# A change to a kernel

A Trainium2 kernel in raw Bass. Each change is traced through the code before it is run; then its result is given, and at the end why.

## The inputs

From the reference program:

~~~python
kernel_name = 'mk_conv_preact_d4_conv_nchw256_3a5a90'
~~~

The reference program's inputs, by name, type and shape:

~~~text
x: float32 [2, 256, 56, 56]
L0_conv_qkv_w: float32 [768, 256]
L0_conv_qkv_b: float32 [768]
L0_conv_proj_w: float32 [256, 256]
L0_conv_proj_b: float32 [256]
L0_conv_relative_bias: float32 [169, 8]
L1_conv_kernel: float32 [4, 4]
L2_conv_cfc: float32 [256, 2]
L2_conv_theta_w: float32 [128, 256]
L2_conv_theta_b: float32 [128]
L2_conv_phi_w: float32 [128, 256]
L2_conv_phi_b: float32 [128]
L2_conv_g_w: float32 [128, 256]
L2_conv_g_b: float32 [128]
L2_conv_out_w: float32 [256, 128]
L2_conv_out_b: float32 [256]
L3_conv_Wq: float32 [128, 256]
L3_conv_Wk: float32 [128, 256]
L3_conv_Wv: float32 [128, 256]
L3_conv_Wo: float32 [256, 128]
L3_conv_base_w: float32 [1, 1]
L3_conv_spline_w: float32 [1, 1, 8]
L3_conv_spline_scaler: float32 [1, 1]
~~~

## The kernel

This version passes the check below. Parts that the changes do not touch are left out, as marked.

~~~python
from contextlib import ExitStack, contextmanager
import numpy as np
import concourse.bass as bass
from concourse import mybir
F32 = mybir.dt.float32
ALU = mybir.AluOpType
ACT = mybir.ActivationFunctionType
AX = mybir.AxisListType
P = 128
B = 2
HALVES = 2
UNITS = B * HALVES
IMG = 56
L = IMG * IMG
CHUNK = 8 * IMG
CHUNKS = L // CHUNK
GN_EPS = 1e-5
WS = 7
# ... lines 19 to 22 left out
TILE = 2 * IMG
# ... lines 24 to 26 left out
WIN = 4
COLS = (WS + 1) * WS * WIN
# ... lines 29 to 34 left out
ONEHOT_OFF = 147
# ... lines 36 to 43 left out
HALF = L // 2
SUB = HALF // 4
# ... lines 46 to 100 left out
def conv_preact_kernel(nc, x, qkv_w, qkv_b, proj_w, proj_b, rel_bias, fir, cfc, theta_w, theta_b,
                       phi_w, phi_b, g_w, g_b, out_w, out_b, wq3, wk3, wv3, wo3, base_w, spline_w,
                       spline_scaler, mask_dram, spline_m, out):
    with ExitStack() as ctx:
        def sb(name, shape):
            return ctx.enter_context(nc.sbuf_tensor(name, shape, F32))
        m = OnChip()
        m.X = sb("X", [P, UNITS, L])
# ... lines 109 to 137 left out
def opening(nc, m, a, bias_dram):
    with ExitStack() as st:
        sem = st.enter_context(signals(nc, "load"))
        wnat = st.enter_context(nc.sbuf_tensor("wnat", [P, W_BLOCKS, P], F32))
        turned = [st.enter_context(nc.psum_tensor(f"turned{i}", [P, 4, P], F32)) for i in range(2)]
        sb = lambda name, shape: st.enter_context(nc.sbuf_tensor(name, shape, F32))
# ... lines 144 to 155 left out
        laid_out, copied, stored = sem("bias_laid_out"), sem("bias_rows_copied"), sem("bias_rows_stored")
        blocks0 = ((0, P), (P, BIAS_ROWS - P))
        QKV_GROUPS = 3
        with nc.Block() as block:
# ... lines 160 to 203 left out
            def _(pool):
# ... lines 205 to 209 left out
                g3 = m.group[:, :].rearrange("p (g c) -> p g c", c=8)
# ... lines 211 to 222 left out
            def _(pe):
# ... lines 224 to 235 left out
                for k, (u0, nu) in enumerate(blocks0):
                    def place(s):
                        return m.onehot[:, ONEHOT_OFF + u0 + s:ONEHOT_OFF + u0 + s + nu]
                    for dy in range(WS):
                        for w in range(WIN):
                            at = (dy * WIN + w) * HEADS0
                            pe.matmul(rp[k][0:nu, at:at + HEADS0], place(6 * dy - KEYS * w), m.rb[:, 3, 3, :], start=True, stop=True)
                    for w in range(WIN):
                        for side in range(2):
                            at = (WS * WIN + w * 6 + 3 * side) * HEADS0
# ... lines 246 to 298 left out
        sb = lambda name, shape: st.enter_context(nc.sbuf_tensor(name + tag, shape, F32))
# ... lines 300 to 349 left out
def attention0(nc, m, b, mask_dram, bias_dram):
    scale = float(HD0) ** -0.5
# ... lines 352 to 361 left out
def project_queries0(nc, m, b, xn, Q, O, qb, scale):
    with ExitStack() as st:
# ... lines 364 to 366 left out
        with nc.Block() as block:
# ... lines 368 to 391 left out
            def _(act):
# ... lines 393 to 396 left out
                for n in range(HALVES * CHUNKS):
                    k, o = n // HALVES, n % HALVES
                    act.wait_ge(q_made, n + 1)
                    placed = [None]
# ... lines 401 to 419 left out
def row_pairs0(nc, m, b, xn, Q, O, mask_dram, bias_dram):
    with ExitStack() as st:
        sem = st.enter_context(signals(nc, f"a0_{b}"))
        sb = lambda name, shape: st.enter_context(nc.sbuf_tensor(f"{name}_{b}", shape, F32))
        ps = lambda name, shape: st.enter_context(nc.psum_tensor(f"{name}_{b}", shape, F32))
# ... lines 425 to 430 left out
        bias = [sb(f"bias{r}", [TILE, 4, HALVES, COLS]) for r in range(2)]
        A = [sb(f"A{r}", [TILE, 4, HALVES, COLS]) for r in range(2)]
        kvp = [ps(f"kvp{r}", [P, 512]) for r in range(2)]
        scp = ps("scp", [P, 4, 512])
# ... lines 435 to 454 left out
        with nc.Block() as block:
# ... lines 456 to 465 left out
            def _(act):
                def stage(eng, t, r, turn):
                    eng.wait_ge(kv_made, t + 1)
                    eng.activation(xt[r][:, :, :], xn[:, :, bass.ds(TILE * t, TILE)], ACT.Copy).then_inc(xt_ready, 1)
                    eng.wait_ge(tables_loaded[r], 48 * (turn + 1))
                    eng.wait_ge(scores_added, t + 1)
                    for h in range(4):
                        for f in range(HALVES):
                            dst = bias[r][:, h, f, 0:WS * WS * WIN].rearrange("p (y x w) -> p y x w", y=WS, x=WS)
                            src = rows[r][:, 0:WS * WIN * HEADS0].rearrange("p (y w e) -> p y w e", y=WS, w=WIN)[:, :, :, 4 * f + h]
                            eng.activation(dst, src.unsqueeze(2).to_broadcast([TILE, WS, WS, WIN]), ACT.Copy)
                    for f in range(HALVES):
                        for w in range(WIN):
                            dst = bias[r][:, :, f, WS * WS * WIN:].rearrange("p h (x w) -> p h x w", w=WIN)[:, :, 1:WS, w]
                            at = WS * WIN * HEADS0 + w * 6 * HEADS0
                            src = rows[r][:, at:at + 6 * HEADS0].rearrange("p (s e) -> p e s", e=HEADS0)[:, 4 * f:4 * f + 4, :]
                            last = eng.activation(dst, src, ACT.Copy)
                    last.then_inc(bias_ready, 1)
# ... lines 484 to 487 left out
                def stage(eng, t, r, turn):
                    eng.wait_ge(scores_added, t + 1)
                    for f in range(HALVES):
                        eng.tensor_copy(fixed_cols(qt[r][:, f, :]), block_cols(Q[:, f, :], t)).then_inc(qt_ready, 1)
# ... lines 492 to 501 left out
            def _(pe):
# ... lines 503 to 521 left out
                def back(eng, t, r, turn):
# ... lines 523 to 533 left out
            def _(dve):
                def front(eng, t, r, turn):
# ... lines 536 to 541 left out
                    eng.tensor_tensor(A[r][:, :, :, :].rearrange("p h f c -> p h (f c)"), scp[0:TILE, :, 0:HALVES * COLS],
                                      bias[r][:, :, :, :].rearrange("p h f c -> p h (f c)"), ALU.add).then_inc(scores_added, 1)
                def back(eng, t, r, turn):
# ... lines 545 to 549 left out
                dve.sem_inc(kv_ready, 6)
                dve.sem_inc(scores_added, 2)
                dve.sem_inc(o_added, HALVES)
                dve.sem_inc(bias_ready, 2)
                ramp(dve, front, back)
                dve.wait_ge(o_added, HALVES * (TILES + 1))
def border0(nc, m, b, xn, Q, O):
    with ExitStack() as st:
        sem = st.enter_context(signals(nc, f"a0_{b}"))
        sb = lambda name, shape: st.enter_context(nc.sbuf_tensor(f"{name}_{b}", shape, F32))
        ps = lambda name, shape: st.enter_context(nc.psum_tensor(f"{name}_{b}", shape, F32))
# ... lines 561 to 585 left out
        def keys(s, i):
            at = [pixel(s, n) for n in range(len(steps[s]))]
# ... lines 588 to 593 left out
        with nc.Block() as block:
# ... lines 595 to 605 left out
            def _(act):
# ... lines 607 to 621 left out
                def place(s):
                    nq, j = queries(s), steps[s][0]
                    at = CORNER0 + nq * j if corner(s) else PAIR0 + 6 + nq * j
                    act.wait_ge(o_made, s + 1)
                    act.activation(O[:, :, at:at + nq * len(steps[s])], o_bank(s).rearrange("p f w q -> p f (w q)"), ACT.Copy).then_inc(o_placed, 1)
# ... lines 627 to 635 left out
            def _(pe):
                for side in range(2):
                    at = ONEHOT_OFF - (IMG - 1) * side
# ... lines 639 to 645 left out
                def keys_values(s):
# ... lines 647 to 654 left out
                    for n in range(len(steps[s])):
                        at = pixel(s, n)
# ... lines 657 to 660 left out
                def scores(s):
# ... lines 662 to 667 left out
                    for n, j in enumerate(steps[s]):
                        for f in range(HALVES):
                            at = slot(s, n) * width(s)
# ... lines 671 to 694 left out
            def _(dve):
# ... lines 696 to 709 left out
                def add_bias(s):
                    n = len(steps[s])
                    dve.wait_ge(s_made, s + 1)
                    if corner(s):
# ... lines 714 to 716 left out
                        dve.sem_inc(s_taken, 1)
                        return
                    a = ae[s % 2][:, 0:n, :, 0:24]
                    dve.tensor_tensor(a.rearrange("p w f (h q) -> p (w f) h q", q=6), s_bank(s).rearrange("p w f (h q) -> p (w f) h q", q=6),
                                      emask[:, :, :].rearrange("p s q -> p (s q)").unsqueeze(1).unsqueeze(1).to_broadcast([PAIR_W, n * HALVES, 4, 6]),
                                      ALU.mult).then_inc(s_taken, 1)
# ... lines 723 to 730 left out
def project_out0(nc, m, b, O):
    with ExitStack() as st:
# ... lines 733 to 737 left out
        with nc.Block() as block:
# ... lines 739 to 748 left out
            def _(dve):
                for n in range(2 * len(spans)):
                    f, k = n % 2, n // 2
                    dve.wait_ge(y_made, n + 1)
                    X = m.X[:, HALVES * b + f, :]
# ... lines 754 to 773 left out
def blur1(nc, m):
# ... lines 775 to 779 left out
    with ExitStack() as st:
# ... lines 781 to 786 left out
        with nc.Block() as block:
# ... lines 788 to 792 left out
            def _(act):
                for u in range(UNITS):
# ... lines 795 to 797 left out
                    act.activation(pad[u % 2][:, PAD:PAD + IMG, PAD:PAD + IMG], m.X[:, u, :].rearrange("p (r c) -> p r c", c=IMG),
                                   ACT.Identity, bias=m.nbias[:, u:u + 1], scale=m.rstd[:, u:u + 1]).then_inc(padded, 1)
# ... lines 800 to 812 left out
            def _(dve):
                for j, (a, b) in enumerate(places[:TAPS_PE]):
                    t = tap(a, b)
                    dve.tensor_scalar(diag[j][:, :], m.ident[:, :], m.fir[:, t:t + 1], None, ALU.mult).then_inc(diag_ready, 1)
                done = 0
                for u in range(UNITS):
                    img = m.X[:, u, :].rearrange("p (r c) -> p r c", c=IMG)
                    dve.wait_ge(padded, u + 1)
                    for a, b in places[TAPS_PE:]:
                        if done:
                            dve.wait_ge(tapped, done)
                        dve.scalar_tensor_tensor(img, pad[u % 2][:, a:a + IMG, b:b + IMG], m.fir[:, tap(a, b):tap(a, b) + 1], img,
                                                 ALU.mult, ALU.add).then_inc(tapped, 1)
                        done += 1
                    dve.wait_ge(tapped, done)
                    for k in range(CHUNKS):
                        dve.wait_ge(pe_summed, CHUNKS * u + k + 1)
                        X = m.X[:, u, CHUNK * k:CHUNK * (k + 1)]
                        dve.tensor_tensor(X, X, sums[k][:, 0:CHUNK], ALU.add).then_inc(added, 1)
# ... lines 832 to 865 left out
def channel_gate2(nc, m, gate_scale, gate_bias):
    with ExitStack() as st:
        sb = lambda name: st.enter_context(nc.sbuf_tensor(name, [P, UNITS], F32))
        mean, scaled, std, z, ez, r2, z0 = (sb("cg_" + n) for n in ("mean", "scaled", "std", "z", "ez", "r2", "z0"))
        sem = st.enter_context(signals(nc, "gate"))
# ... lines 871 to 875 left out
        with nc.Block() as block:
            @block.vector
            def _(dve):
                done = [0]
                def link(ins):
                    done[0] += 1
                    ins.then_inc(chain, 1)
# ... lines 883 to 886 left out
                link(dve.tensor_tensor(scaled[:, :], m.mv[:, :, 1], r2[:, :], ALU.mult))
                dve.tensor_scalar(scaled[:, :], scaled[:, :], float(L) / (L - 1), 1e-5, ALU.mult, ALU.add).then_inc(var_ready, 1)
                link(dve.tensor_tensor(units(z0), units(mean), both(0), ALU.mult))
                dve.wait_ge(std_ready, 1)
                link(dve.tensor_tensor(units(z), units(std), both(1), ALU.mult))
# ... lines 892 to 895 left out
                link(dve.tensor_tensor(gate_scale[:, :], m.rstd[:, :], z0[:, :], ALU.mult))
                link(dve.tensor_tensor(gate_bias[:, :], m.nbias[:, :], z0[:, :], ALU.mult))
            @block.scalar
            def _(act):
# ... lines 900 to 902 left out
                act.activation(ez[:, :], z[:, :], ACT.Exp, scale=-1.0).then_inc(exp_ready, 1)
def project2(nc, m, b, theta, phi, gT, gate_scale, gate_bias):
    with ExitStack() as st:
        pp = [st.enter_context(nc.psum_tensor(f"pp{i}_{b}", [P, 512], F32)) for i in range(8)]
# ... lines 907 to 910 left out
        with nc.Block() as block:
            @block.gpsimd
            def _(pool):
                pool.wait_ge(gated, HALVES)
                pool.memset(gT[0:P - TAIL2, KEY_TILES2 - 1, :], 0.0).then_inc(with_s, 1)
                for f in range(HALVES):
                    X = m.X[:, HALVES * b + f, :]
                    pool.tensor_tensor(X, X, s[:, f, :], ALU.add).then_inc(with_s, 1)
                pool.wait_ge(with_s, HALVES + 1)
            @block.vector
            def _(dve):
                for f in range(HALVES):
                    u = HALVES * b + f
                    dve.tensor_scalar(s[:, f, :], m.X[:, u, :], gate_scale[:, u:u + 1], gate_bias[:, u:u + 1], ALU.mult, ALU.add).then_inc(gated, 1)
# ... lines 925 to 931 left out
            def _(act):
                for k in range(CHUNKS):
                    for j, dst in enumerate((theta, phi)):
                        act.wait_ge(made, 3 * k + j + 1)
                        act.activation(dst[:, CHUNK * k:CHUNK * (k + 1)], pp[(3 * k + j) % 8][:, 0:CHUNK], ACT.Identity, bias=m.bias2[:, j:j + 1]).then_inc(kept_a, 1)
                act.wait_ge(kept_a, 2 * CHUNKS)
            @block.tensor
            def _(pe):
                pe.wait_ge(gated, HALVES)
                for n in range(JOBS):
# ... lines 942 to 948 left out
                    bank = pp[n % 8]
                    if j < 2:
                        for i in range(HALVES):
                            mm = pe.matmul(bank[:, 0:CHUNK], m.WT[:, (W_THETA, W_PHI)[j] + i, :], s[:, i, CHUNK * k:CHUNK * (k + 1)],
                                           start=(i == 0), stop=(i == 1))
                    else:
                        for q in range(4 if k < CHUNKS - 1 else 1):
                            at = min(P * (4 * k + q), L - P)
                            for i in range(HALVES):
                                mm = pe.matmul(bank[:, P * q:P * (q + 1)], s[:, i, at:at + P], m.WT[:, W_G + i, :],
                                               start=(i == 0), stop=(i == 1))
                    mm.then_inc(made, 1)
def softmax2(nc, m, b, theta, phi, gT, nl):
# ... lines 962 to 965 left out
    halves = lambda u: 1 if isinstance(u, int) and u == LAST else 2
# ... lines 967 to 969 left out
    with ExitStack() as st:
        sem = st.enter_context(signals(nc, f"a2_{b}"))
        sb = lambda name, shape: st.enter_context(nc.sbuf_tensor(f"a2_{name}_{b}", shape, F32))
        ps = lambda name, shape: st.enter_context(nc.psum_tensor(f"a2_{name}_{b}", shape, F32))
# ... lines 974 to 979 left out
        gmax = [sb(f"gmax{r}", [P, 2, 4]) for r in range(2)]
        rmax = [sb(f"rmax{r}", [P, 2]) for r in range(2)]
        nmax = [sb(f"nmax{r}", [P, 2]) for r in range(2)]
        rsum = [sb(f"rsum{r}", [P, 2]) for r in range(2)]
        rinv = [sb(f"rinv{r}", [P, 2]) for r in range(2)]
        scp = [ps(f"scores{i}", [P, 2, 512]) for i in range(2)]
        tp = [ps(f"turned{i}", [P, 2, PAIR2]) for i in range(2)]
        op = [ps(f"op{r}", [P, 2, PAIR2]) for r in range(2)]
        q_ready, s_made, s_copied, max_step, max_ready, exp_done, turned, copied_v, copied_a, pv_done, inv_ready, ones_set, spread_kept, share_made, shares_spread, o_placed = (
            sem(n) for n in ("q_ready", "s_made", "s_copied", "max_step", "max_ready", "exp_done", "turned", "copied_v", "copied_a", "pv_done", "inv_ready", "ones_set", "spread_kept", "share_made", "shares_spread", "o_placed"))
        def copied(c, u):
            return (copied_v, ON_V * (u + 1) + c // 2 + 1) if c % 2 else (copied_a, ON_A * (u + 1) + c // 2 + 1)
        def copy_chunk(eng, copy, u, r, c, done):
            ring, tiles, cols = (c + r) % 2, len(tiles_of(c)), queries_of(u)
            eng.wait_ge(turned, CH * u + c + 2 * CH + 1)
            eng.wait_ge(pv_done, CH * u + c + CH - 1)
            copy(probT[ring][:, 0:tiles, 0:cols], tp[ring][:, 0:tiles, 0:cols]).then_inc(done, 1)
        with nc.Block() as block:
# ... lines 998 to 1008 left out
            def _(pe):
                def scores(eng, u, r):
                    eng.wait_ge(q_ready, u + 1)
                    for h in range(halves(u)):
                        for g in range(4):
                            eng.wait_ge(s_copied, 8 * u + 4 * h + g + 1)
                            for j in range(2):
                                at = SUB2 * (2 * g + j)
                                mm = eng.matmul(scp[g % 2][:, j, 0:SUB2], q[r][:, P * h:P * (h + 1)], phi[:, at:at + SUB2], start=True, stop=True)
                            mm.then_inc(s_made, 1)
                def values(eng, u, r):
                    eng.wait_ge(exp_done, 2 * u + halves(u))
                    for c in range(CH + 1):
                        if c < CH:
                            eng.wait_ge(*(copied(c - 2, u) if c >= 2 else copied(c + CH - 2, u - 1)))
# ... lines 1024 to 1026 left out
                            mm.then_inc(turned, 1)
                        if c == 1:
                            eng.wait_ge(o_placed, u + 1)
                        if c >= 1:
                            cols = queries_of(u)
                            eng.wait_ge(*copied(c - 1, u))
# ... lines 1033 to 1041 left out
                pe.sem_inc(s_made, 16)
                pe.sem_inc(turned, 2 * CH)
                pe.sem_inc(pv_done, CH)
# ... lines 1045 to 1047 left out
            def _(dve):
                def row_max(eng, u, r):
                    eng.wait_ge(turned, CH * (u + 1))
                    for h in range(halves(u)):
                        for g in range(4):
                            eng.wait_ge(s_made, 8 * u + 4 * h + g + 17)
                            eng.tensor_scalar(prob[r][h][:, 2 * SUB2 * g:2 * SUB2 * (g + 1)].rearrange("p (j c) -> p j c", j=2), scp[g % 2][:, :, 0:SUB2],
                                              1.0, None, ALU.mult, ALU.max, accum_out=gmax[r][:, h, g:g + 1]).then_inc(s_copied, 1)
                        eng.wait_ge(s_copied, 8 * u + 4 * h + 6)
                        eng.tensor_reduce(rmax[r][:, h:h + 1], gmax[r][:, h, :], AX.X, ALU.max).then_inc(max_step, 1)
                        eng.wait_ge(max_step, 2 * u + h + 1)
                        eng.tensor_scalar(nmax[r][:, h:h + 1], rmax[r][:, h:h + 1], -1.0, None, ALU.mult).then_inc(max_ready, 1)
                def normalise(eng, u, r):
# ... lines 1061 to 1064 left out
                    for h in range(halves(u)):
                        eng.tensor_scalar(share[r][:, h, :], m.ident[:, :], rinv[r][:, h:h + 1], None, ALU.mult).then_inc(share_made, 1)
                def keep_spread(eng, u, r):
# ... lines 1068 to 1072 left out
                    eng.tensor_tensor(place, op[r][:, 0, 0:cols], spread[:, 0:cols], ALU.mult).then_inc(o_placed, 1)
                dve.sem_inc(s_copied, 2)
                dve.sem_inc(copied_v, ON_V)
                dve.sem_inc(o_placed, 2)
                pipeline(dve, TURNS2, [(row_max, 0), (keep_spread, 2), (normalise, 1)])
                dve.wait_ge(o_placed, TURNS2 + 2)
            @block.scalar
            def _(act):
# ... lines 1081 to 1083 left out
                def exponent(eng, u, r):
                    for h in range(halves(u)):
                        eng.wait_ge(max_ready, 2 * u + h + 1)
                        eng.activation(prob[r][h][:, :], prob[r][h][:, :], ACT.Exp, bias=nmax[r][:, h:h + 1],
                                       accum_out=rsum[r][:, h:h + 1]).then_inc(exp_done, 1)
                act.sem_inc(copied_a, ON_A)
                pipeline(act, TURNS2, [(copies, 1), (exponent, 0)])
                act.wait_ge(exp_done, 2 * TURNS2 - 1)
def project_out2(nc, m, b, nl):
    with ExitStack() as st:
# ... lines 1094 to 1096 left out
        with nc.Block() as block:
# ... lines 1098 to 1105 left out
            def _(dve):
                for n in range(HALVES * CHUNKS):
                    f, k = n // CHUNKS, n % CHUNKS
                    dve.wait_ge(made, n + 1)
                    X = m.X[:, HALVES * b + f, CHUNK * k:CHUNK * (k + 1)]
                    dve.scalar_tensor_tensor(X, yp[n % 8][:, 0:CHUNK], m.bias2[:, 2 + f:3 + f], X, ALU.add, ALU.add).then_inc(added, 1)
# ... lines 1112 to 1115 left out
BLOCKS3 = PAIRS3 * TILES3
# ... lines 1117 to 1126 left out
def pipeline_pairs(eng, stages):
    lags = max(lag for _, lag in stages)
    def edge(k):
        for fn, lag in stages:
            if 0 <= k - lag < BLOCKS3:
# ... lines 1132 to 1134 left out
    for p in range(PAIRS3):
        first = TILES3 * p
        for k in range(first, first + head):
            edge(k)
        with eng.Fori(0, turns) as i:
            for k in (first + head, first + head + 1):
                for fn, lag in stages:
                    fn(eng, 2 * i + (k - lag), (k - lag) % 2, p)
        for k in range(first + head + 2 * turns, first + TILES3):
            edge(k)
    for k in range(BLOCKS3, BLOCKS3 + lags):
# ... lines 1146 to 1163 left out
def spline_constants3(nc, m, k):
    c = k.c
    with ExitStack() as st:
# ... lines 1167 to 1170 left out
        with nc.Block() as block:
            @block.vector
            def _(dve):
                done = [0]
                def link(ins):
                    done[0] += 1
                    ins.then_inc(chain, 1)
                    dve.wait_ge(chain, done[0])
                link(dve.tensor_scalar(scaled[:, :], m.coef[:, :], m.scaler[:, :], None, ALU.mult))
                link(dve.tensor_tensor(prod[:, :, :], m.smat[:, :, :], scaled[:, :].unsqueeze(1).to_broadcast([P, 8, 8]), ALU.mult))
                link(dve.tensor_reduce(c[:, :], prod[:, :, :], AX.X, ALU.add))
                link(dve.tensor_scalar(k.half_base[:, :], m.basew[:, :], 0.5, None, ALU.mult))
                link(dve.tensor_tensor(k.linear[:, :], c[:, 2:3], k.half_base[:, :], ALU.add))
                link(dve.tensor_tensor(k.fold[:, :], m.ident[:, 0:QT3], m.ident[:, QT3:2 * QT3], ALU.add))
                for j in range(2):
                    link(dve.tensor_scalar(k.steps[j][:, :], m.ident[:, :], c[:, 5 + j:6 + j], None, ALU.mult))
def project3(nc, m, b, k3):
    scale = 1.0 / float(np.sqrt(HD3))
    with ExitStack() as st:
        sb = lambda name, shape: st.enter_context(nc.sbuf_tensor(f"{name}_{b}", shape, F32))
# ... lines 1191 to 1193 left out
        pp = [st.enter_context(nc.psum_tensor(f"p3p{i}_{b}", [P, 512], F32)) for i in range(8)]
# ... lines 1195 to 1197 left out
        with nc.Block() as block:
# ... lines 1199 to 1207 left out
            def _(sp):
                sp.wait_ge(ones_set, 3)
                for k in range(CHUNKS):
                    cols = slice(CHUNK * k, CHUNK * (k + 1))
# ... lines 1212 to 1216 left out
                    some = slice(tiles3(k).start, tiles3(k).stop)
# ... lines 1218 to 1220 left out
            def _(dve):
                for f in range(HALVES):
                    u = HALVES * b + f
                    dve.tensor_scalar(xn[:, f, :], m.X[:, u, :], m.rstd[:, u:u + 1], m.nbias[:, u:u + 1], ALU.mult, ALU.add).then_inc(normed, 1)
# ... lines 1225 to 1231 left out
            def _(act):
                for k in range(CHUNKS):
                    for j, dst in enumerate((Q, K)):
                        act.wait_ge(made, 3 * k + j + 1)
                        act.activation(dst[:, CHUNK * k:CHUNK * (k + 1)], pp[(3 * k + j) % 8][:, 0:CHUNK], ACT.Copy, scale=(scale, 1.0)[j]).then_inc(kept_a, 1)
                act.wait_ge(kept_a, 2 * CHUNKS)
            @block.tensor
            def _(pe):
                pe.wait_ge(normed, HALVES)
                for n in range(JOBS):
# ... lines 1242 to 1248 left out
                    bank = pp[n % 8]
                    if j < 2:
                        for i in range(HALVES):
                            mm = pe.matmul(bank[:, 0:CHUNK], m.WT[:, (W_Q3, W_K3)[j] + i, :], xn[:, i, CHUNK * k:CHUNK * (k + 1)],
                                           start=(i == 0), stop=(i == 1))
                    else:
                        for q, tile in enumerate(tiles3(k)):
                            at = first_key3(tile)
                            for i in range(HALVES):
                                mm = pe.matmul(bank[:, P * q:P * (q + 1)], xn[:, i, at:at + P], m.WT[:, W_V3 + i, :],
                                               start=(i == 0), stop=(i == 1))
                    mm.then_inc(made, 1)
def kan_attention3(nc, m, k3, out):
    QUART = L // 4
    c, half_base, linear, steps = k3.c, k3.half_base, k3.linear, k3.steps
    with ExitStack() as st:
        sem = st.enter_context(signals(nc, "a3"))
        sb = lambda name, shape: st.enter_context(nc.sbuf_tensor(f"a3_{name}", shape, F32))
        ps = lambda name, shape: st.enter_context(nc.psum_tensor(f"a3_{name}", shape, F32))
        K = [sb(f"K{r}", [P, 4, SUB]) for r in range(2)]
        V = [sb(f"V{r}", [P, KEY_TILES3, V1]) for r in range(2)]
        q = [sb(f"q{r}", [P, QT3]) for r in range(2)]
        prob = [sb(f"prob{r}", [P, L]) for r in range(2)]
        probT = [sb(f"probT{r}", [P, 4, P]) for r in range(2)]
        x = [sb(f"x{g}", [P, QUART]) for g in range(4)]
        a = sb("a", [P, QUART])
        v1 = [sb(f"v1{g}", [P, QUART]) for g in range(2)]
        v2 = [sb(f"v2{g}", [P, QUART]) for g in range(2)]
# ... lines 1277 to 1285 stand in the diff
        scp = ps("scores", [P, 2, 512])
        up = ps("right_sides", [P, 2, 512])
        fp = ps("kan", [P, 2, 512])
        tp = ps("turned", [P, 4, P])
        op = ps("weighed", [P, V1])
        yp = up[:, :, SUB:SUB + QT3]
        folded = scp[:, 0, SUB:SUB + QT3]
        S, U, F = scp[:, :, 0:SUB], up[:, :, 0:SUB], fp[:, :, 0:SUB]
# ... lines 1294 to 1303 stand in the diff
                def load_pair(p):
                    bb, pair = p // 2, p % 2
                    rows = k3.k_dram[bb][VW * pair:VW * (pair + 1), :].rearrange("p (g j c) -> p g j c", g=4, j=2)
                    for j in range(2):
                        sp.dma_start(K[p % 2][VW * j:VW * (j + 1), :, :], rows[:, :, j, :]).then_inc(loaded, 16)
                    sp.dma_start(V[p % 2][:, :, :], k3.v_dram[bb][:, :, V1 * pair:V1 * (pair + 1)]).then_inc(loaded, 16)
                def store(bb, cols):
                    for f in range(HALVES):
                        sp.dma_start(out[bb, f * P:(f + 1) * P].rearrange("c h w -> c (h w)")[:, cols], m.X[:, HALVES * bb + f, cols]).then_inc(out_stored, 16)
                stores = 0
                for T in range(BLOCKS3):
# ... lines 1315 to 1323 left out
                    if t == 6 and p + 1 < PAIRS3:
                        sp.wait_ge(loaded, 48 * (p + 1))
                        if p >= 1:
                            sp.wait_ge(s_made, 4 * TILES3 * p + 8)
                            sp.wait_ge(weighed, 7 * TILES3 * p + 2)
                        load_pair(p + 1)
                    if T == 2 * TILES3 + 8:
                        sp.wait_ge(x_added, 2 * TILES3 + 4)
                        store(0, slice(0, L))
                        stores += HALVES
                    if p == 3 and t % 7 == 6 and t > 6:
                        c = t // 7 - 1
                        sp.wait_ge(x_added, 3 * TILES3 + 7 * (c + 1) + 4)
                        store(1, slice(CHUNK * c, CHUNK * (c + 1)))
                        stores += HALVES
                sp.wait_ge(x_added, BLOCKS3 + 4)
                store(1, slice(CHUNK * (CHUNKS - 1), L))
# ... lines 1341 to 1344 left out
            def _(pool):
                def line(g):
                    def stage(eng, t, r, p):
                        n = 4 * t + g
                        eng.wait_ge(clipped, 2 * n + 4)
                        eng.wait_ge(with_tanh, n + 2)
                        eng.sem_inc(waits_met_p, 1)
                        eng.tensor_scalar(inner[g % 2][:, :], x[g][:, :], c[:, 0:1], c[:, 1:2], ALU.mult, ALU.add).then_inc(line_made, 1)
                    return stage
                def square(g):
                    def stage(eng, t, r, p):
                        z = inner[g % 2][:, :]
                        eng.wait_ge(line_made, 4 * t + g + 1)
                        eng.tensor_tensor(z, z, x[g][:, :], ALU.mult).then_inc(inner_made, 1)
                    return stage
                def cube(g, j):
                    def stage(eng, t, r, p):
                        n, s, v = 4 * t + g, (s1, s2)[j][g][:, :], (v1, v2)[j][g % 2][:, :]
                        eng.wait_ge(s_ready, 2 * n + j + 1)
                        eng.tensor_tensor(s, s, v, ALU.mult).then_inc(cubed, 1)
                    return stage
                pool.memset(by_query[:, :], 0.0).then_inc(margin_set, 1)
                pool.sem_inc(cubed, 4)
                order = []
                for g in range(4):
                    (g1, l1), (g2, l2) = (((g - back) % 4, int(g < back)) for back in (1, 2))
                    order += [(line(g2), l2), (cube(g2, 1), l2), (square(g2), l2), (cube(g1, 0), l1)]
                pipeline_pairs(pool, order)
            @block.tensor
            def _(pe):
                def scores(g):
                    def stage(eng, t, r, p):
                        if g == 0:
                            eng.wait_ge(q_ready, 32 * t + 32)
                            eng.wait_ge(loaded, 48 * p + 48)
                        eng.wait_ge(clipped, 8 * t + 2 * g + 2)
                        eng.wait_ge(with_tanh, 4 * t + g + 1)
                        for j in range(2):
                            for h in range(2):
                                rows = slice(VW * j + HD3 * h, VW * j + HD3 * (h + 1))
                                mm = eng.matmul(scp[QT3 * h:QT3 * (h + 1), j, 0:SUB], q[r][rows, :], K[p % 2][rows, g, :], start=True, stop=True)
                        mm.then_inc(s_made, 1)
                    return stage
# ... lines 1388 to 1394 stand in the diff
                            eng.wait_ge(cubed, 2 * n + i + 5)
                            for j in range(2):
                                mm = eng.matmul(up[:, j, 0:SUB], steps[i][:, :], cubes[g][:, SUB * j:SUB * (j + 1)], start=(i == 0), stop=(i == 1))
                        mm.then_inc(right_made, 1)
                    return stage
                def turn(ch):
                    last = (min(P * TURNED3[ch + 1], L) - 1) // QUART
                    def stage(eng, t, r, p):
                        eng.wait_ge(exp_done, 4 * t + last + 9)
                        eng.wait_ge(copied, 7 * t + ch + 1)
                        for j, k in enumerate(turned3(ch)):
                            at = first_key3(k)
                            mm = eng.transpose(tp[:, j, :], prob[r][:, at:at + P], m.ident[:, :])
                        mm.then_inc(turned, 1)
                    return stage
                def weigh(ch):
                    def stage(eng, t, r, p):
                        if ch == 0:
                            eng.wait_ge(placed, 2 * t + 2)
                        eng.wait_ge(copied, 7 * t + ch + 2)
                        for j, k in enumerate(turned3(ch)):
                            mm = eng.matmul(op[:, :], probT[(r + ch) % 2][:, j, :], V[p % 2][:, k, :], start=(k == 0), stop=(k == KEY_TILES3 - 1))
                        mm.then_inc(weighed, 1)
                    return stage
# ... lines 1419 to 1425 stand in the diff
                    mm.then_inc(y_made, 1)
                def fold_heads(eng, t, r, p):
                    rows = slice(VW * (p % 2), VW * (p % 2 + 1))
                    eng.wait_ge(placed, 2 * t + 4)
                    eng.wait_ge(clipped, 8 * t + 30 if not isinstance(t, int) else min(8 * t + 30, 8 * BLOCKS3 + 2))
                    eng.wait_ge(with_tanh, 4 * t + 15 if not isinstance(t, int) else min(4 * t + 15, 4 * BLOCKS3 + 3))
                    eng.matmul(folded[rows, :], by_query[:, :], k3.fold[:, :], start=True, stop=True).then_inc(heads_folded, 1)
                pe.sem_inc(s_made, 8)
                pe.sem_inc(y_made, 1)
                pe.sem_inc(heads_folded, 1)
                pe.sem_inc(right_made, 4)
                pe.sem_inc(turned, 14)
                pe.sem_inc(weighed, 2)
                pipeline_pairs(pe, [(scores(0), 0), (right_side(2), 1), (weigh(5), 3), (weigh(6), 3), (turn(0), 2),
                                      (scores(1), 0), (project_out, 4), (right_side(3), 1), (turn(1), 2), (weigh(0), 2), (turn(2), 2),
                                      (fold_heads, 3), (scores(2), 0), (right_side(0), 0), (weigh(1), 2), (turn(3), 2), (weigh(2), 2), (turn(4), 2),
# ... lines 1442 to 1458 stand in the diff
                        n = 4 * t + g
                        eng.wait_ge(all_added, n + 1)
                        if g == 0:
                            eng.wait_ge(o_ready, t + 1)
                        eng.wait_ge(tanh_made, n + 1)
                        eng.wait_ge(inner_made, n + 1)
                        eng.scalar_tensor_tensor(F, S, half_base[:, :], banked(inner[g % 2][:, :]), ALU.mult, ALU.add).then_inc(with_tanh, 1)
                    return stage
                def times_x(g):
                    def stage(eng, t, r, p):
                        n = 4 * t + g
                        eng.wait_ge(with_tanh, n + 4)
                        eng.scalar_tensor_tensor(F, F, linear[:, :], banked(x[g][:, :]), ALU.add, ALU.mult).then_inc(based, 1)
                    return stage
                def left(g, j):
                    def stage(eng, t, r, p):
                        n = 4 * t + g
                        eng.wait_ge(cubed, 2 * n + j + 5)
                        if j == 0:
                            eng.wait_ge(based, n + 1)
                        else:
                            eng.wait_ge(left_added, 2 * n + 9)
                        eng.scalar_tensor_tensor(F, banked((s1, s2)[j][g][:, :]), c[:, 3 + j:4 + j], F, ALU.mult, ALU.add).then_inc(left_added, 1)
                    return stage
# ... lines 1483 to 1494 stand in the diff
                    X = m.X[:, HALVES * (p // 2):HALVES * (p // 2 + 1), bass.ds(QT3 * (t - TILES3 * p), QT3)]
                    eng.tensor_tensor(X, X, yp, ALU.add).then_inc(x_added, 1)
# ... lines 1497 to 1521 stand in the diff
                def tanh(g):
                    def stage(eng, t, r, p):
                        n = 4 * t + g
                        eng.wait_ge(clipped, 2 * n + 8 if not isinstance(t, int) else min(2 * n + 8, 8 * BLOCKS3 + 2))
                        if isinstance(t, int) and n + 3 > 4 * BLOCKS3:
                            eng.wait_ge(with_tanh, n + 3)
                        eng.activation(S, banked(x[g][:, :]), ACT.Tanh, scale=0.5).then_inc(tanh_made, 1)
                    return stage
                def magnitude(g):
                    def stage(eng, t, r, p):
                        n = 4 * t + g
                        eng.wait_ge(clipped, 2 * n + 4)
                        eng.wait_ge(v_ready, 3 * n + 3)
                        eng.activation(a[:, :], x[g][:, :], ACT.Abs).then_inc(v_ready, 1)
                    return stage
                def beyond(g, j):
                    def stage(eng, t, r, p):
                        n = 4 * t + g
                        eng.wait_ge(v_ready, 3 * n + 4)
                        eng.wait_ge(cubed, 2 * n + 1 + j)
                        eng.activation((v1, v2)[j][g % 2][:, :], a[:, :], ACT.Relu, bias=(-KNOT_IN, -KNOT_OUT)[j]).then_inc(v_ready, 1)
                    return stage
                def squared(g, j):
                    def stage(eng, t, r, p):
                        n = 4 * t + g
                        eng.wait_ge(v_ready, 3 * n + 5 + j)
                        eng.wait_ge(left_added, 2 * n + 1 + j)
                        eng.wait_ge(right_made, n + 1)
                        eng.activation((s1, s2)[j][g][:, :], (v1, v2)[j][g % 2][:, :], ACT.Square).then_inc(s_ready, 1)
                    return stage
                def copies(ch):
                    def stage(eng, t, r, p):
                        eng.wait_ge(turned, 7 * t + ch + 15)
                        eng.wait_ge(weighed, 7 * t + ch + 1)
                        n = len(turned3(ch))
                        eng.copy(probT[(r + ch) % 2][:, 0:n, :], tp[:, 0:n, :]).then_inc(copied, 1)
                    return stage
                def place(eng, t, r, p):
                    eng.wait_ge(inverted, t + 1)
                    eng.wait_ge(heads_folded, t + 1)
                    for h in range(2):
                        rows, cols = slice(QT3 * h, QT3 * (h + 1)), slice(HD3 * h, HD3 * (h + 1))
                        eng.activation(by_query[rows, cols], op[rows, cols], ACT.Copy, scale=rinv[rows, :]).then_inc(placed, 1)
                def keep_o(eng, t, r, p):
                    rows = slice(VW * (p % 2), VW * (p % 2 + 1))
                    eng.wait_ge(heads_folded, t + 2)
                    eng.wait_ge(y_made, t + 1)
# ... lines 1569 to 1576 stand in the diff
                act.sem_inc(copied, 1)
                act.wait_ge(margin_set, 1)
                act.sem_inc(placed, 2)
                act.sem_inc(o_ready, 3)
                order = []
                for g, early, e, late in ((0, (copies(0), 2), (exponent(1), 2), (place, 3)), (1, (copies(1), 2), (exponent(2), 2), (copies(2), 2)),
                                          (2, (copies(3), 2), (exponent(3), 2), (copies(4), 2)), (3, (copies(5), 2), (exponent(0), 1), (copies(6), 2))):
                    order += [(tanh((g - 2) % 4), int(g < 2))] + [(keep_o, 3)] * (g == 2) + [(magnitude(g), 0), early, (beyond(g, 0), 0), e, (beyond(g, 1), 0),
                              (squared(g, 0), 0), late, (squared(g, 1), 0)]
                pipeline_pairs(act, order)
_INS = ["x", "L0_conv_qkv_w", "L0_conv_qkv_b", "L0_conv_proj_w", "L0_conv_proj_b", "L0_conv_relative_bias", "L1_conv_kernel",
# ... lines 1588 to 1606 left out
~~~

## The check

Each version is built for the chip and then run in the instruction-level simulator with its race detector on. The run must end, and the outputs must be finite and agree with the reference within bounds. A version can fail by a data race, a semaphore race, a deadlock, NaN or inf, wrong values, a read of memory that it has not written, or a refusal by the build. The simulator fills memory that was never written with NaN and refuses most reads of bytes that still belong to an earlier tile.

## Change 1, to the kernel above

~~~diff
--- before.py
+++ after.py
@@ -1277,9 +1277,7 @@
         s1 = [sb(f"s1{g}", [P, QUART]) for g in range(4)]
         s2 = [sb(f"s2{g}", [P, QUART]) for g in range(4)]
         inner = [sb(f"inner{g}", [P, QUART]) for g in range(2)]
-        gmax = [sb(f"gmax{r}", [P, 4]) for r in range(2)]
-        rmax = [sb(f"rmax{r}", [P, 1]) for r in range(2)]
-        nmax = [sb(f"nmax{r}", [P, 1]) for r in range(2)]
+        gmin = [sb(f"gmin{r}", [P, 4]) for r in range(2)]
         rinv = sb("rinv", [P, 1])
         by_query = sb("by_query", [P, VW])
         o = sb("o", [P, QT3])
@@ -1294,10 +1292,10 @@
         banked = lambda ap: ap.rearrange("p (j c) -> p j c", j=2)
         part = lambda r, g: prob[r][:, QUART * g:QUART * (g + 1)]
         (loaded, q_ready, inverted, heads_folded, o_ready, y_made, x_added, out_stored, margin_set, s_made, clipped, v_ready, s_ready, cubed, line_made, inner_made, tanh_made, with_tanh, based, left_added,
-         right_made, right_gated, all_added, max_found, max_ready, exp_done, turned, copied, weighed, placed, waits_met_v, waits_met_p) = (
+         right_made, right_gated, all_added, exp_done, turned, copied, weighed, placed, waits_met_v, waits_met_p) = (
             sem(n) for n in ("loaded", "q_ready", "inverted", "heads_folded", "o_ready", "y_made", "x_added", "out_stored", "margin_set", "s_made", "clipped", "v_ready", "s_ready", "cubed", "line_made", "inner_made",
-                             "tanh_made", "with_tanh", "based", "left_added", "right_made", "right_gated", "all_added", "max_found",
-                             "max_ready", "exp_done", "turned", "copied", "weighed", "placed", "waits_met_v", "waits_met_p"))
+                             "tanh_made", "with_tanh", "based", "left_added", "right_made", "right_gated", "all_added",
+                             "exp_done", "turned", "copied", "weighed", "placed", "waits_met_v", "waits_met_p"))
         with nc.Block() as block:
             @block.sync
             def _(sp):
@@ -1388,7 +1386,7 @@
                 def right_side(g):
                     def stage(eng, t, r, p):
                         n = 4 * t + g
-                        eng.wait_ge(right_gated, n + 1)
+                        eng.wait_ge(right_gated, 2 * n + 2)
                         if g == 0:
                             eng.wait_ge(x_added, t + 1)
                         for i, cubes in enumerate((s1, s2)):
@@ -1419,7 +1417,7 @@
                 def project_out(eng, t, r, p):
                     eng.wait_ge(o_ready, t + 4)
                     eng.wait_ge(x_added, t + 4)
-                    eng.wait_ge(right_gated, 4 * t + 16 if not isinstance(t, int) else min(4 * t + 16, 4 * BLOCKS3 + 1))
+                    eng.wait_ge(right_gated, 8 * t + 32 if not isinstance(t, int) else min(8 * t + 32, 8 * BLOCKS3 + 2))
                     rows = slice(VW * (p % 2), VW * (p % 2 + 1))
                     for f in range(HALVES):
                         mm = eng.matmul(yp[:, f, :], m.WT[rows, W_O3 + f, :], o[rows, :], start=True, stop=True)
@@ -1442,17 +1440,22 @@
                                       (scores(3), 0), (right_side(1), 0), (weigh(3), 2), (turn(5), 2), (weigh(4), 2), (turn(6), 2)])
             @block.vector
             def _(dve):
-                def gate(g):
-                    def stage(eng, t, r, p):
+                def gate(g, j):
+                    def stage(eng, t, r, p):
+                        at = slice(SUB * j, SUB * (j + 1))
                         eng.wait_ge(right_made, 4 * t + g + 5)
                         eng.wait_ge(turned, 7 * t + min(2 * g + 2, 7))
-                        eng.scalar_tensor_tensor(banked(part(r, g)), banked(x[g][:, :]), 0.0, U, ALU.is_gt, ALU.mult).then_inc(right_gated, 1)
+                        eng.scalar_tensor_tensor(part(r, g)[:, at], x[g][:, at], 0.0, up[:, j, 0:SUB], ALU.is_gt, ALU.mult).then_inc(right_gated, 1)
                     return stage
                 def clip(g, j):
                     def stage(eng, t, r, p):
                         if j == 0:
                             eng.wait_ge(s_made, 4 * t + g + 9)
-                        eng.tensor_scalar(x[g][:, SUB * j:SUB * (j + 1)], scp[:, j, 0:SUB], 6.0, -6.0, ALU.min, ALU.max).then_inc(clipped, 1)
+                        first, end = ((0, SUB), (SUB, SUB + SUB // 2), (SUB + SUB // 2, 2 * SUB))[j]
+                        bank = first // SUB
+                        ins = eng.tensor_scalar(x[g][:, first:end], scp[:, bank, first - SUB * bank:end - SUB * bank], 6.0, -6.0, ALU.min, ALU.max)
+                        if j != 1:
+                            ins.then_inc(clipped, 1)
                     return stage
                 def add_tanh(g):
                     def stage(eng, t, r, p):
@@ -1483,12 +1486,15 @@
                 def add_right(g):
                     def stage(eng, t, r, p):
                         n = 4 * t + g
-                        eng.wait_ge(right_gated, n + 2)
+                        eng.wait_ge(right_gated, 2 * n + 4)
                         eng.wait_ge(left_added, 2 * n + 10)
+                        if g == 3:
+                            eng.wait_ge(exp_done, 4 * t + 4)
+                        eng.wait_ge(all_added, n + 1)
                         f = banked(part(r, g))
                         eng.sem_inc(waits_met_v, 1)
-                        eng.tensor_tensor_reduce(out=f, in0=F, in1=f, scale=1.0, scalar=-3.0e38, op0=ALU.add, op1=ALU.max,
-                                                 accum_out=gmax[r][:, g:g + 1]).then_inc(all_added, 1)
+                        eng.tensor_tensor_reduce(out=f, in0=F, in1=f, scale=-1.0, scalar=gmin[r][:, g - 1:g] if g else 3.0e38, op0=ALU.add, op1=ALU.min,
+                                                 accum_out=gmin[r][:, g:g + 1]).then_inc(all_added, 1)
                     return stage
                 def add_output(eng, t, r, p):
                     eng.wait_ge(y_made, t + 2)
@@ -1497,25 +1503,18 @@
                 def invert(eng, t, r, p):
                     eng.wait_ge(weighed, 7 * t + 9)
                     eng.reciprocal(rinv[:, :], op[:, VW:V1]).then_inc(inverted, 1)
-                def row_max(eng, t, r, p):
-                    eng.wait_ge(all_added, 4 * t + 5)
-                    eng.tensor_reduce(rmax[r][:, :], gmax[r][:, :], AX.X, ALU.max).then_inc(max_found, 1)
-                def negated_max(eng, t, r, p):
-                    eng.wait_ge(max_found, t + 1)
-                    eng.wait_ge(exp_done, 4 * t + 4)
-                    eng.tensor_scalar(nmax[r][:, :], rmax[r][:, :], -1.0, None, ALU.mult).then_inc(max_ready, 1)
                 dve.sem_inc(clipped, 2)
                 dve.sem_inc(with_tanh, 3)
                 dve.sem_inc(left_added, 8)
-                dve.sem_inc(right_gated, 1)
+                dve.sem_inc(right_gated, 2)
                 dve.sem_inc(all_added, 1)
                 dve.sem_inc(x_added, 4)
                 order = []
                 for g in range(4):
-                    (g2, l2), (g3, l3) = (((g - back) % 4, int(g < back)) for back in (2, 3))
-                    between = {1: ([(invert, 3)], []), 2: ([], [(add_output, 4)]), 3: ([(row_max, 1)], [(negated_max, 1)])}.get(g, ([], []))
-                    order += [(add_tanh(g3), l3)] + between[0] + [(times_x(g3), l3)] + between[1] + [(left(g3, 0), l3), (clip(g, 0), 0), (left(g3, 1), l3),
-                              (clip(g, 1), 0), (add_right(g3), l3), (gate(g2), l2)]
+                    g3, l3 = (g - 3) % 4, int(g < 3)
+                    small = {1: [(invert, 3)], 2: [(add_output, 4)]}.get(g, [])
+                    order += small + [(gate(g3, 0), l3), (add_tanh(g3), l3), (gate(g3, 1), l3), (times_x(g3), l3), (clip(g, 0), 0), (left(g3, 0), l3),
+                              (clip(g, 1), 0), (left(g3, 1), l3), (clip(g, 2), 0), (add_right(g3), l3)]
                 pipeline_pairs(dve, order)
             @block.scalar
             def _(act):
@@ -1569,8 +1568,8 @@
                     eng.copy(o[rows, :], folded[rows, :]).then_inc(o_ready, 1)
                 def exponent(g):
                     def stage(eng, t, r, p):
-                        eng.wait_ge(max_ready, t + 1)
-                        eng.activation(part(r, g), part(r, g), ACT.Exp, bias=nmax[r][:, :]).then_inc(exp_done, 1)
+                        eng.wait_ge(all_added, 4 * t + 5)
+                        eng.activation(part(r, g), part(r, g), ACT.Exp, scale=-1.0, bias=gmin[r][:, 3:4]).then_inc(exp_done, 1)
                     return stage
                 act.sem_inc(v_ready, 3)
                 act.sem_inc(exp_done, 8)
~~~

### Trace

**Step 1. The diff in order.**
- Hunk 1277: `gmax`, `rmax`, `nmax` become `gmin[r]`, [P, 4].
- Hunk 1294: semaphores `max_found`, `max_ready` go.
- Hunk 1388: `right_side` waits `right_gated` 2n+2.
- Hunk 1419: `project_out` waits `right_gated` 8t+32, with a capped form.
- Hunk 1442: `gate(g, j)` is split by bank of `up`; `clip` gets three pieces, of which piece 1 has no increment.
- Hunk 1483: `add_right` uses scale -1, a chained min through `gmin`, and new waits.
- Hunk 1497: `row_max` and `negated_max` go; `right_gated` is seeded with 2; the DVE order is rewritten, with `gate` now at `g3` and `add_output` first in its slot.
- Hunk 1569: `exponent` waits `all_added`, with scale -1 and bias `gmin[r][:, 3:4]`.

**Step 2. Frame.** SUB = 392, QUART = 784, and `part` spans 784 columns. Number the work n = 4t+g, and call DVE's g-th part of edge k slot 4k+g. Then `clip(n)` is in slot n. `g3`, `l3` put the add_tanh, times_x, left, add_right and gate of n in slot n+3. The removed order had `gate(g2)` at the end of slot n+2.

**Step 3. Arithmetic.** Assume `tensor_tensor_reduce` stores scale*(in0+in1) and folds with min from `scalar`. The part then holds -(F+f), and column 3 of `gmin` holds -(row max). `Exp` computes exp(-part + gmin) = exp(score - max), as before. The Trainium skill does not say whether this instruction takes a [P, 1] initial value, so no refusal can be shown. F is the only PSUM tensor input, which is legal.

**Step 4. Is `gmin` read stale?** `add_right` waits `all_added` n+1. With seed 1, that means the n earlier ones have completed. At n=1 the wait is for 2, so column 0 has been written. At g=0 the scalar is the immediate 3.0e38. The same-engine read has its semaphore wait.

**Step 5. Is `gmin` column 3 overwritten under ACT?** `exp_done` is seeded with 8. The wait 4t+4 equals 8+4(t-1), so all exponents of t-2, the last users of ring r, are done. At t=0 the wait is 4, below 8. `exponent` waits 4t+5 = 1+4(t+1), so all four parts are in place. Both directions are ordered.

**Step 6. `clip`.** The pieces are 0:392 from bank 0, 392:588 from bank 1 columns 0:196, and 588:784 from bank 1 columns 196:392. They cover x[g]. The count remains two per n. Piece 1 precedes piece 2 on the strict FIFO of DVE, and the printed waits on `clipped` are all even: 2n+4, 2n+8, 8t+2g+2, 8t+30. Piece 2's increment therefore stands for the set. Overwriting x[g] in slot n needs gate(n-4) finished. `add_right` of n-4 waited for `right_gated` 2(n-4)+4, which covers both halves.

**Step 7. scp banks.** `scores(n)` waits for the clips of n-1 and `with_tanh` n+1, meaning add_tanh up to n-3. `tanh(n-2)` waits `clipped` 2n+4, meaning clip(n). `keep_o` reads bank 0 on ACT, and add_tanh(g=0) of block t waits `o_ready` t+1, seeded with 3, hence keep_o of t-3. No DVE access to scp falls between: slot 4k+3 begins with gate, which reads `up`, then that add_tanh. The new order preserves this.

**Step 8. Part reuse and counts.** Gate waits `turned` 7t+min(2g+2, 7) against seed 14: for g=0 that is two turns of t-2, issued in slots 4t and 4t+1, while the gate is in slot 4t+3. `right_side(n)` at 2n+2 with seed 2 means both halves of gates 0..n-1. `project_out` at 8t+32 means 4t+15 whole gates, the last 4t+14. The old value 4t+16 with seed 1 gave the same. The final cap 8*196+2 = 1570 is exactly reachable.

**Step 9. Does the later gate create a cycle?** PE issues `right_side(n)` in slot n+2 and DVE gates it in slot n+3. PE slot 4k+1 has scores(1), project_out(k-4), right_side(4k-1). project_out needs gate(4k-2), in DVE slot 4k+1 after `invert(k-3)`, which needs weigh(6) from PE slot 4k. Every dependency points back to an earlier item. No deadlock appears here.

**Step 10. What did the old gate position order in `up`?** `yp = up[:, :, SUB:SUB + QT3]` shares both banks of `up` with the right sides in columns 0:392. `add_output` has only `eng.wait_ge(y_made, t + 2)` before its `tensor_tensor(X, X, yp, ALU.add)`. In the PE order, `(project_out, 4), (right_side(3), 1)` are neighbours, so right_side(4k-1) writes `up[:, j, 0:SUB]` directly after project_out(k-4) makes `y_made` true. `right_side` waits on `x_added` only under `if g == 0`.

Before the change, gate(4k-1) closed DVE slot 4k+1 and waited for right_side(4k-1); `add_output` came later, in slot 4k+2. That wait kept the pair apart, and right_side(4k) then waited for `x_added`.

**Step 11. Does anything replace it?** Slot 4k+2 is now `small + [(gate(g3, 0), l3), ...]`: add_output(k-4) first, gate(4k-1, 0) after it. Take k=4. PE finishes project_out(0), so `y_made` is 2. DVE finishes slot 17, whose gates are for n=14, and starts add_output(0) on `y_made` 2. PE's right_side(15) needs `right_gated` 32, which gate(14, 1) in slot 17 supplies, plus `cubed` 35 and 36. Those come from squared(15, j), ACT slot 15, through Pool slots 16 and 17. None waits on add_output(0).

In the other direction, among the latest DVE waits before add_output are `right_made` for n=14, `s_made` for scores(17) (issued before project_out), `tanh_made` for n=14, `left_added`, `all_added`, and `y_made`. None implies right_side(15) complete. ACT's `squared` waits on `right_made` only for n-4. The pair is unordered both ways.

**Step 12. Is that a fault although columns differ?** The Trainium skill's PSUM page states that a TensorE write and a VectorE read in one bank × quadrant collide even at disjoint columns. Here both banks and all 128 partitions are shared. The pattern repeats for k=5 and for each middle edge up to k=195.

**Step 13. Weighing.** The min chain, clip pieces, counts and exponent bias hold on the printed lines. The moved gate removes the only order between add_output(k-4) and right_side(4k-1) in `up`. The forecast is a PSUM bank conflict, first at edge 4. The remaining doubts are the [P, 1] initial value, and whether the detector reports same-bank accesses at different columns.

Verdict before the run: it fails with a data race (chance of passing: 13 in 100).

### Result

The version failed with a data race.

~~~text
PsumBankConflict: PSUM bank conflict (core 0): DVE READ(a3_right_sides) and the earlier PE WRITE(a3_right_sides) both use PSUM bank 2, partitions 0-31, and nothing orders them: the earlier instruction is PE instruction #6088 and engine DVE is only synchronized with PE instructions through #6085.
Prior Instruction I-12011 :  PE Matmult wait:S[cubed_a3]>=R[PE_tmp_12008] out=[dt.float32@a3_right_sides_set:[[1024, 128], [1, 392]]] in=[dt.float32@a3_s23_set:[[784, 128], [1, 392]], dt.float32@diag_d2_set:[[128, 128], [1, 128]]] start_tensor_calc=False stop_tensor_calc=True tile_size=(128, 128) tile_position=(0, 0) 
Current Instruction I-16793 : DVE TensorTensor out=[dt.float32@X_set:R[DVE_tmp_16798][[12544, 128], [3136, 2], [1, 64]]] in=[dt.float32@X_set:R[DVE_tmp_16798][[12544, 128], [3136, 2], [1, 64]], dt.float32@a3_right_sides_set+392:[[1024, 128], [512, 2], [1, 64]]] op=AluOpType.add  update:S[x_added_a3]++1
~~~

## Trying a fix

Steps 10 and 11 found this fault. I-16793 is `add_output` reading `yp` at column 392 of `a3_right_sides`; I-12011, PE #6088, is a `right_side` matmul into columns 0 to 391, and DVE knows PE only through #6085. The read must follow the `right_made` wait of gate(4k-1), which is now its successor.

~~~diff
--- before.py
+++ after.py
@@ -1513,6 +1513,6 @@
                 for g in range(4):
                     g3, l3 = (g - 3) % 4, int(g < 3)
-                    small = {1: [(invert, 3)], 2: [(add_output, 4)]}.get(g, [])
-                    order += small + [(gate(g3, 0), l3), (add_tanh(g3), l3), (gate(g3, 1), l3), (times_x(g3), l3), (clip(g, 0), 0), (left(g3, 0), l3),
+                    before, after = {1: ([(invert, 3)], []), 2: ([], [(add_output, 4)])}.get(g, ([], []))
+                    order += before + [(gate(g3, 0), l3)] + after + [(add_tanh(g3), l3), (gate(g3, 1), l3), (times_x(g3), l3), (clip(g, 0), 0), (left(g3, 0), l3),
                               (clip(g, 1), 0), (left(g3, 1), l3), (clip(g, 2), 0), (add_right(g3), l3)]
                 pipeline_pairs(dve, order)
~~~

In slot 4k+2 gate(4k-1, 0) waits for right_side(4k-1), whose last matmul raises `right_made` after both banks are written. `add_output` then follows, and right_side(4k) still waits for its `x_added`. No cycle arises: project_out(k-4) and right_side(4k-1) both precede that wait on PE. Counts stay unchanged and `invert` keeps its place. The remaining risk is a later fault of the change, such as the chained minimum, that the early stop hid. Chance of passing: 85 in 100.

The patched version passed the check.

The run confirms that `add_output` behind `(gate(g3, 0), l3)` passes; the patched version was not run on a chip. The patch cures the fault: the read of `yp` now starts after the right side's last matmul. It gives up the overlap of `add_output` with that right side. The split, later gate stays. By the printed counts a capped `right_made` wait inside `add_output` would serve as well; it was not run. No run tested a hunk alone.

## Why change 1 failed

The deciding rule comes from the Trainium skill's PSUM page: a TensorE write and a VectorE read of one bank and quadrant must be ordered even at different columns. Before the change, the gate closing the preceding DVE part waited on `right_made` ahead of `add_output`; the change put that gate behind `add_output`, and no other wait orders the pair. By that page an overlap on a chip raises `PSUM_COLLISION` and can corrupt the read, so results on a chip can be wrong (not run there).

The trace in hindsight. The forecast was right, and steps 10 and 11 decided it. Step 12 stops one edge short in "up to k=195": `right_side(3)` has lag 1, so `0 <= k - lag < BLOCKS3` still holds at k=196, where `add_output` of block 192 stands beside it. That takes `BLOCKS3` as 196, as the cap in step 8 does.

The first run settles that the checker reports different columns of one bank. The patched version keeps the [P, 1] initial value, the min chain and the three-piece `clip`, so the step 3 doubt about refusal closes for this check. Step 3 assumed the scaling and fold of `tensor_tensor_reduce`, and the pass agrees with that assumption. No second fault showed.

To carry over. When a stage is moved later in an engine's order, list the waits it carried and check which later instructions relied on them, including those touching other columns of the same PSUM bank.
